# Mixture-of-experts feed-forward passes before and after multi-head attention

A Trainium2 kernel in raw Bass, and a series of changes to it. Each change is traced through the code, then its result is given.

Every engine runs `ffn(0)`, `attention()` and `ffn(1)` as its own instruction stream, and only semaphores order one stream against another. A feed-forward pass takes 32 turns over token pages. In each turn TensorE (PE) writes gate and up products to PSUM, ScalarE and VectorE (DVE) form the hidden rows, and GpSimd scatters the results to DRAM. Attention splits queries and keys into three bf16 parts, stores them to DRAM, reloads them as stacks, and works through 16 units of 8 chunks with 4 score tiles each. Row maxima for later blocks alternate between `pair[0]` and `pair[1]` (banks 0 to 3), weighted sums accumulate in `bank[6]`, and score, `o` and `m` tiles share banks 4, 5 and 7 in the order of `USERS`. `bank_free` makes PE wait for the user three turns back in that ring.

## The inputs

The reference program's inputs, by name, type and shape:

~~~text
L0_attn_x: float32 [2, 1024, 128]
L0_attn_W_qkv_v: float32 [32, 128]
L0_attn_W_qkv_u: float32 [384, 32]
L0_attn_W_o_v: float32 [32, 128]
L0_attn_W_o_u: float32 [128, 32]
L0_ffn_gate_w: float32 [128, 32]
L0_ffn_shared_gate_w: float32 [128, 256]
L0_ffn_shared_up_w: float32 [128, 256]
L0_ffn_shared_down_w: float32 [256, 128]
L0_ffn_routed_gate_w: float32 [32, 128, 256]
L0_ffn_routed_up_w: float32 [32, 128, 256]
L0_ffn_routed_down_w: float32 [32, 256, 128]
~~~

## The kernel

This version passes the check below. Parts that the changes do not touch are left out, as marked.

~~~python
from contextlib import ExitStack
import concourse.bass as bass
from concourse import mybir
F32 = mybir.dt.float32
BF16 = mybir.dt.bfloat16
I32 = mybir.dt.int32
U32 = mybir.dt.uint32
ALU = mybir.AluOpType
ACT = mybir.ActivationFunctionType
AX_X = mybir.AxisListType.X
P = 128
BANK = 512
TILES = 16
QUADS = TILES // 4
TOKENS = TILES * P
EXPERTS = 32
INNER = 256
WROW = 3 * INNER
PAGE = P // 2
TURNS = EXPERTS
SLOTS = 2 * TURNS * PAGE
assert (TOKENS - 1) // PAGE <= TURNS
ROW = P + 4
NOWHERE = 4 * TOKENS
EPS = 1e-5
RSQRT_SEED = 0x5F3759DF
TWO_BF16_ONES = 0x3F803F80
NEWTON_STEPS = 3
HEADS = 16
HD = 8
SEQ = 1024
GH = 4
GROUPS = 2 * HEADS // GH
UNITS = 2 * GROUPS
CHUNKS = SEQ // P
QW = 512
STEPS = CHUNKS * GH
AHEAD = 8
MBLOCKS = GH * QW // P
STACKS = GROUPS // 2
Q_OF_K = (3, 2, 1)
QK_ROWS = sum(Q_OF_K) * HD
M_ROWS = 3
HALF = P // 2
SCALE = float(HD) ** -0.5
HEAD_OF_STEP = (2, 3, 0, 1)
def max_block(s):
    low_high, pair_of_tile, tile = s % 2, s // 2 % 2, s // 4
    return 2 * low_high + pair_of_tile, tile
def blocks_beside(u, c):
    at = [MBLOCKS * (u + 1) + AHEAD + 2 * c + i for i in range(2)]
    return [j for j in at if j < MBLOCKS * UNITS]
SCORE_BANKS = (4, 5, 7)
O_CHUNK, M_CHUNK = 2, 5
def bank_users():
    users = [("m", 0)]
    for u in range(UNITS):
        for c in range(CHUNKS):
            users += [("score", STEPS * u + GH * c + k) for k in range(GH - 1)]
            if c == O_CHUNK and u:
                users.append(("o", u - 1))
            if c == M_CHUNK and u + 1 < UNITS:
                users.append(("m", u + 1))
            users.append(("score", STEPS * u + GH * c + GH - 1))
    return users + [("o", UNITS - 1)]
USERS = bank_users()
TURN_OF = {user: i for i, user in enumerate(USERS)}
class Tally:
    def __init__(self, sem):
        self.sem, self.base, self.n = sem, 0, 0
    def done(self, ins):
        ins.then_inc(self.sem, 1)
        self.n += 1
        return self.base + self.n
def ring_signals(n, j, r):
    tiles_per_ffn = len(range(r % 4, TURNS, 4))
    return 16 * n * tiles_per_ffn + 4 * (j - r % 4)
def at_least(eng, sem, value):
    if not isinstance(value, int) or value > 0:
        eng.wait_ge(sem, value)
def build(nc, x_in, w_qkv_v, w_qkv_ut, w_o_v, w_o_ut, gate_w, sh_gate, sh_up, sh_down, r_gate, r_up, r_down, out):
    x_view = x_in.rearrange("b (t p) h -> p (b t) h", p=P)
    out_view = out.rearrange("b (t p) h -> p (b t) h", p=P)
    with ExitStack() as ctx:
        def sb(name, shape, dt=F32):
            return ctx.enter_context(nc.sbuf_tensor(name, shape, dt))
        def sem(name):
            return ctx.enter_context(nc.semaphore(name))
        rows_dram = [nc.dram_tensor(f"rows{n}", (SLOTS, ROW), F32, kind="Internal").ap() for n in range(2)]
        y_dram = [nc.dram_tensor(f"y{n}", (TOKENS, P), F32, kind="Internal").ap() for n in range(2)]
        q_dram = nc.dram_tensor("q_parts", (3, P, 2 * SEQ), BF16, kind="Internal").ap()
        k_dram = nc.dram_tensor("k_parts", (3, 2 * P, SEQ), BF16, kind="Internal").ap()
        pair = [ctx.enter_context(nc.psum_tensor(f"pair{i}", [P, 2 * BANK], F32)) for i in range(2)]
        bank = [pair[i // 2][:, i % 2 * BANK:(i % 2 + 1) * BANK] for i in range(4)]
        bank += [ctx.enter_context(nc.psum_tensor(f"bank{i}", [P, BANK], F32))[:, :] for i in range(4, 8)]
        w_exp = sb("w_exp", [P, EXPERTS * WROW])
        w_sh = sb("w_sh", [P, WROW])
        gate_sb = sb("gate_sb", [P, EXPERTS])
# ... lines 99 to 239 left out
        yT_ready = sem("yT_ready")
        proj_ps = sem("proj_ps")
        proj_added = sem("proj_added")
        stored = sem("stored")
        xn_tile = lambda t: xn[:, t, 0:P]
        quad = lambda g: slice(4 * g, 4 * g + 4)
        part_stores = lambda i: 1 if i // 2 % 2 else 3
        ring_bank = lambda kind, i: bank[SCORE_BANKS[TURN_OF[kind, i] % 3]]
        m_of_heads = lambda a: a.rearrange("p (a j) -> p a j", a=2)
        mpart_of = lambda c: mpart[:, 0:3 * MBLOCKS].rearrange("p (a c j) -> p a c j", a=2, c=3)[:, :, c, :]
        v_bank = lambda i: bank[(2, 3, 6, 7)[i]]
        values_src = lambda i: v_bank(i).rearrange("p (c g h d) -> p g c h d", c=4, g=HEADS // GH, h=GH)
        values_dst = lambda i, g: v_all5[:, i // 2 * GH + g, 4 * (i % 2):4 * (i % 2) + 4, :, 0:HD]
        block = ctx.enter_context(nc.Block())
        @block.sync
        def _(sp):
            for g in range(QUADS):
                sp.dma_start(xres[:, quad(g), :], x_view[:, quad(g), :]).then_inc(x_loaded[g], 16)
            for dst, src in ((gate_sb[:, :], gate_w), (w_sh[:, 0:INNER], sh_gate), (w_sh[:, INNER:2 * INNER], sh_up),
                             (w_sh[:, 2 * INNER:].rearrange("p (c h) -> p c h", c=2), sh_down.rearrange("(c p) h -> p c h", p=P)),
                             (wv_sb[:, :], w_qkv_v), (wut_sb[:, :], w_qkv_ut), (wov_sb[:, :], w_o_v), (wout_sb[:, :], w_o_ut)):
                sp.dma_start(dst, src).then_inc(small_loaded, 16)
            sp.wait_ge(consts_ready, 1)
            sp.dma_start(rows_dram[0].rearrange("(j p) r -> p j r", p=P),
                         empty_row[:, :].unsqueeze(1).broadcast_to([P, TURNS, ROW])).then_inc(prefilled[0], 16)
            w3 = w_exp[:, :].rearrange("p (e w) -> p e w", w=WROW)
            step = EXPERTS // 4
            for e in range(0, EXPERTS, step):
                sp.dma_start(w3[:, e:e + step, 0:INNER], r_gate[e:e + step].rearrange("e h i -> h e i")).then_inc(experts_loaded, 16)
                sp.dma_start(w3[:, e:e + step, INNER:2 * INNER], r_up[e:e + step].rearrange("e h i -> h e i")).then_inc(experts_loaded, 16)
                for c in range(2):
                    sp.dma_start(w3[:, e:e + step, 2 * INNER + c * P:2 * INNER + (c + 1) * P],
                                 r_down[e:e + step, c * P:(c + 1) * P, :].rearrange("e p h -> p e h")).then_inc(experts_loaded, 16)
            def ffn(n):
                sp.wait_ge(scattered, 16 * TILES * (n + 1))
                def load(j, r):
                    at_least(sp, xeT_ps, n * TURNS + j - 3)
                    at_least(sp, ids_done, n * TURNS + j - 3)
                    sp.dma_start(xe[r][:, :], rows_dram[n].rearrange("(s q) r -> s q r", s=2)[:, bass.ds(j * PAGE, PAGE), :]).then_inc(xe_loaded[r], 16)
                    if n == 0:
                        sp.dma_start(rows_dram[1][bass.ds(j * P, P), :], empty_row[:, :]).then_inc(prefilled[1], 16)
                for r in range(4):
                    load(r, r)
# ... lines 283 to 285 left out
                for i in range(4):
                    sp.wait_ge(y_stored[i], ring_signals(n + 1, i, i))
                y_view = y_dram[n].rearrange("(t p) h -> p t h", p=P)
                for g in range(QUADS):
                    sp.dma_start(y_back[:, quad(g), :], y_view[:, quad(g), :]).then_inc(y_loaded[g], 16)
            def attention():
                def store_parts(i):
                    b, half = i // 4, i % 2
                    sp.wait_ge(part2_sb, i + 1)
                    if i // 2 % 2:
                        sp.dma_start(k_dram[:, b * P:(b + 1) * P, half * QW:(half + 1) * QW].rearrange("c p t -> p c t"),
                                     part_sb[i % 4]).then_inc(parts_stored[i % 4], 16)
                    else:
                        for c in range(3):
                            dst = q_dram[c, b * HALF:(b + 1) * HALF, half * 2 * QW:(half + 1) * 2 * QW]
                            sp.dma_start(dst.rearrange("r (h t) -> r h t", t=QW), part_sb[i % 4][:, c, :])\
                                .then_inc(parts_stored[i % 4], 16)
                def load_stacks(g):
                    r = g % STACKS
                    for a in range(2):
                        row = HALF * a
                        for part, n in enumerate(Q_OF_K):
                            rows = slice(row, row + n * HD)
                            row += n * HD
                            q = q_dram[0:n, (2 * g + a) * HD:(2 * g + a + 1) * HD, :]
                            k = k_dram[part, (2 * g + a) * 2 * HD:(2 * g + a + 1) * 2 * HD, :].rearrange("(d l) t -> d (l t)", l=2)
                            sp.dma_start(q_stack[r][rows, :, :, :].rearrange("p a l t -> p (a l t)"), q).then_inc(stack_loaded[r], 16)
                            sp.dma_start(k_stack[r][rows, :, :].rearrange("p l t -> p (l t)"),
                                         k.unsqueeze(0).broadcast_to([n, HD, 2 * SEQ])).then_inc(stack_loaded[r], 16)
                def load_m(u):
                    r, half = u // 2 % STACKS, u % 2
                    sp.wait_ge(mT_ready, u + 1)
                    for a in range(2):
                        row = HALF * a + QK_ROWS
                        dst = q_stack[r][row:row + M_ROWS, half, :, :].rearrange("o l t -> o (l t)")
                        src = mT[a * 3 * MBLOCKS // 2:(a + 1) * 3 * MBLOCKS // 2, :]
                        sp.dma_start(dst, src).then_inc(m_loaded[half], 16)
                for i in range(4):
                    store_parts(i)
                sp.wait_ge(stacks_cleared, 1)
                for i in range(4):
                    sp.wait_ge(parts_stored[i], 16 * part_stores(i))
                load_stacks(0)
                load_stacks(1)
                for i in range(4, 8):
                    store_parts(i)
                load_stacks(2)
                load_m(0)
                load_stacks(3)
                for i in range(4):
                    sp.wait_ge(parts_stored[i], 32 * part_stores(i))
                for u in range(1, UNITS):
                    load_m(u)
                    done = (u - 1) // 2
                    if u % 2 and 1 <= done <= STACKS:
                        sp.wait_ge(pv_done, CHUNKS * 2 * done)
                        load_stacks(STACKS + done - 1)
            ffn(0)
            attention()
            ffn(1)
            for g in range(QUADS):
                sp.wait_ge(out_ready, g + 1)
                sp.dma_start(out_view[:, quad(g), :], xres[:, quad(g), :]).then_inc(stored, 16)
            sp.wait_ge(stored, 16 * QUADS)
        @block.gpsimd
        def _(pool):
# ... lines 352 to 372 left out
            def clear_stacks():
                pool.wait_ge(xn_ready, QUADS)
                pool.wait_ge(pool_own, own.done(nc.gpsimd.memset(v_all[:, :, :], 1.0)))
                for i in range(STACKS):
                    for top in (HALF // 2, HALF + HALF // 2):
                        w = own.done(nc.gpsimd.memset(k_stack[i][top:top + HALF // 2, :, :].bitcast(I32), TWO_BF16_ONES))
                        pool.wait_ge(pool_own, w)
                pool.sem_inc(stacks_cleared, 1)
# ... lines 381 to 388 left out
                def store(j, r):
                    pool.wait_ge(y_done, n * TURNS + j + 1)
                    pool.sem_inc(stores_begun, 1)
                    nc.gpsimd.indirect_dma_start(
                        y_dram[n], bass.IndirectOffsetOnAxis(slot_token[:, r:r + 1].bitcast(U32), 0),
                        yb[r % 4][:, :], None, bounds_check=TOKENS - 1, oob_is_err=False).then_inc(y_stored[r % 4], 16)
# ... lines 395 to 403 left out
                def values(g, r):
                    src = v_all[:, g, :].rearrange("p (c h d) -> p c h d", c=CHUNKS, h=GH)
                    nc.gpsimd.tensor_copy(v_grp[r][:, :, :, 0:HD + 1], src).then_inc(vgrp_ready, 1)
# ... lines 407 to 417 left out
                def rest(i):
                    pool.wait_ge(part0_sb, i + 1)
                    nc.gpsimd.tensor_tensor(rest_sb[i % 2], rest_sb[i % 2], part_sb[i % 4][:, 0, :],
                                            ALU.subtract).then_inc(rest_pool_ready, 1)
                def part2(i):
                    pool.wait_ge(part1_sb, i + 1)
                    nc.gpsimd.tensor_tensor(part_sb[i % 4][:, 2, :], rest_sb[i % 2], part_sb[i % 4][:, 1, :],
                                            ALU.subtract).then_inc(part2_sb, 1)
# ... lines 426 to 448 left out
        def _(act):
            def xnT_out(use, g, b):
                act.wait_ge(xnT_ps, use * QUADS + g + 1)
                nc.scalar.activation(xnT[:, g * BANK:(g + 1) * BANK], b, ACT.Copy).then_inc(xnT_ready, 1)
            def transposed(use, first=0, last=QUADS):
                act.wait_ge(rstd_ready, (1, 2 + first // 2, 4)[use])
                for g in range(first, last + 1):
                    if g < last:
                        t = 4 * g + 3
                        nc.scalar.activation(xn_tile(t), xres[:, t, :], ACT.Identity, scale=rstd[:, t:t + 1],
                                             bias=shift[:, t:t + 1]).then_inc(xn_act_ready, 1)
                    if g > first:
                        xnT_out(use, g - 1, bank[(g - 1) % 2])
            def ffn(n):
# ... lines 463 to 470 left out
                def x_out(j, r):
                    act.wait_ge(xeT_ps, base + j + 1)
                    at_least(act, gu_ps, base + j - 1)
                    nc.scalar.activation(xeT[r % 2][:, :], bank[5 + r % 2][:, 0:P], ACT.Copy).then_inc(xeT_sb, 1)
                def silu(j, r):
                    act.wait_ge(gu_ps, base + j + 1)
                    at_least(act, h_done, base + j - 1)
                    nc.scalar.activation(silu_sb[r % 2][:, 0:INNER], bank[r % 2][:, 0:INNER], ACT.Silu).then_inc(silu_done, 1)
                def y_out(j, r):
                    act.wait_ge(y_ps, base + j + 1)
                    at_least(act, y_stored[r % 4], ring_signals(n, j, r))
                    nc.scalar.activation(yb[r % 4][:, :], bank[(4, 7)[r % 2]][:, 0:P], ACT.Copy).then_inc(y_done, 1)
                act.wait_ge(shh_sb, 8 * (n + 1))
                x_out(0, 0)
                def turn(j, r):
                    if not isinstance(j, int) or j + 1 < TURNS:
                        x_out(j + 1, r + 1)
                    silu(j, r)
                    if not isinstance(j, int) or j >= 3:
                        y_out(j - 3, r + 5)
# ... lines 491 to 499 left out
            def attention():
                act.wait_ge(weights_ps, 1)
                for part in range(2):
                    nc.scalar.activation(w_qkv[:, part * P:(part + 1) * P].rearrange("p (g d l) -> p g l d", g=HEADS // 2, l=2),
# ... lines 504 to 507 left out
                def part0(i):
                    act.wait_ge(qk_ps, i + 1)
                    if i >= 4:
                        act.wait_ge(parts_stored[i % 4], 16 * part_stores(i))
                        act.wait_ge(part2_sb, i - 1)
                        nc.scalar.activation(rest_sb[i % 2], bank[4 + i % 4][:, :], ACT.Copy)
                    nc.scalar.activation(part_sb[i % 4][:, 0, :], bank[4 + i % 4][:, :], ACT.Copy).then_inc(part0_sb, 1)
                def part1(i):
                    if i < 4:
                        act.wait_ge(rest_ready, i + 1)
                    else:
                        act.wait_ge(rest_pool_ready, i - 3)
                    nc.scalar.activation(part_sb[i % 4][:, 1, :], rest_sb[i % 2], ACT.Copy).then_inc(part1_sb, 1)
                part0(0)
                for i in range(1, 4):
                    part0(i)
                    part1(i - 1)
                part1(3)
                transposed(1, 2, 4)
                for i in (4, 6):
                    part0(i)
                    part0(i + 1)
                    part1(i)
                    part1(i + 1)
                act.wait_ge(stacks_cleared, 1)
                for i in range(2, 4):
                    act.wait_ge(v_ps, i + 1)
                    src = values_src(i)
                    for g in range(HEADS // GH):
                        ins = nc.scalar.activation(values_dst(i, g), src[:, g], ACT.Copy)
                    ins.then_inc(v_act_sb, 1)
                def m_out(u):
                    act.wait_ge(mT_ps, u + 1)
                    at_least(act, m_loaded[(u - 1) % 2], 32 * ((u + 1) // 2))
                    nc.scalar.activation(mT[:, :], ring_bank("m", u)[0:3 * MBLOCKS, 0:P // 2].bitcast(BF16), ACT.Copy).then_inc(mT_ready, 1)
                def yT_out(g):
                    act.wait_ge(yT_ps, g + 1)
                    nc.scalar.activation(xnT[:, g * BANK:(g + 1) * BANK], bank[3], ACT.Copy).then_inc(yT_ready, 1)
                def unit(u):
                    turns_left = UNITS - u
                    for c in range(CHUNKS):
                        for k in range(GH):
                            i = c * GH + k
                            act.wait_ge(score_ps, STEPS * u + i + 1)
                            at_least(act, pv_done, CHUNKS * u + c - 1)
                            nc.scalar.activation(prob[c % 2 * GH + HEAD_OF_STEP[k]], ring_bank("score", STEPS * u + i), ACT.Exp,
                                                 scale=SCALE).then_inc(prob_ready, 1)
                            if i == 2 and u:
                                sums_out(u - 1)
                            if i == GH * M_CHUNK + 2 and turns_left > 1:
                                m_out(u + 1)
                            if turns_left == 2 and i == 28:
                                yT_out(0)
                            if turns_left == 1 and i in (0, 16):
                                yT_out({0: 1, 16: 2}[i])
                            if turns_left == 1 and i in (24, 28):
                                xnT_out(2, {24: 0, 28: 1}[i], bank[3])
                def sums_out(u):
                    act.wait_ge(pv_done, CHUNKS * (u + 1))
                    at_least(act, o_ps, u)
                    nc.scalar.activation(oT[:, :], bank[6], ACT.Copy).then_inc(oT_ready, 1)
                m_out(0)
                nc.scalar.activation(escore[:, :], top[:, :], ACT.Exp)
                for i in range(4):
                    act.wait_ge(parts_stored[i], 32 * part_stores(i))
                for u in range(UNITS):
                    unit(u)
# ... lines 575 to 581 left out
        def _(dve):
            own = Tally(dve_own)
            def after(ins):
                dve.wait_ge(dve_own, own.done(ins))
            def add_projection(g):
                rows = xres[:, quad(g), :]
                dve.wait_ge(proj_ps, g + 1)
                return nc.vector.tensor_tensor(rows, rows, bank[0].rearrange("p (t h) -> p t h", h=P), ALU.add)\
                    .then_inc(proj_added, 1)
            def statistics(first, last):
                for t in range(4 * first, 4 * last):
                    ins = nc.vector.bn_stats(stats[:, t, :], xres[:, t, :])
                after(ins)
                for t in range(4 * first, 4 * last):
                    ins = nc.vector.bn_aggr(mv[:, t, :], stats[:, t, :])
                after(ins)
            def inverse_std(first, last):
                tiles = slice(4 * first, 4 * last)
                v, r, h = var[:, tiles], rstd[:, tiles], newton[:, tiles]
# ... lines 601 to 603 left out
                for _ in range(NEWTON_STEPS):
                    after(nc.vector.scalar_tensor_tensor(out=h, in0=r, scalar=-0.5, in1=r, op0=ALU.mult, op1=ALU.mult))
                    after(nc.vector.tensor_tensor(h, h, v, ALU.mult))
                    after(nc.vector.scalar_tensor_tensor(out=r, in0=h, scalar=1.5, in1=r, op0=ALU.add, op1=ALU.mult))
            def rows(g, n):
                for t in range(4 * g, 4 * g + n):
                    ins = nc.vector.tensor_scalar(xn_tile(t), xres[:, t, :], mv[:, t, 0:1], rstd[:, t:t + 1],
                                                  ALU.subtract, ALU.mult)
                ins.then_inc(xn_ready, 1)
# ... lines 613 to 654 left out
                def sh_product(i):
                    dve.wait_ge(shsilu_sb, 8 * n + i + 1)
                    at_least(dve, shy_ps, 4 * n + i // 2 - 1)
                    nc.vector.tensor_tensor(h_sh[i // 2 % 2][i % 2], bank[1 + 5 * (i % 2)][:, :], silu_sb[i % 2],
                                            ALU.mult).then_inc(shh_sb, 1)
                def sh_add(q):
                    dve.wait_ge(shy_ps, 4 * n + q + 1)
                    nc.vector.scalar_tensor_tensor(out=xres[:, quad(q), :], in0=bank[7].rearrange("p (t h) -> p t h", h=P),
                                                   scalar=0.5, in1=xres[:, quad(q), :], op0=ALU.mult, op1=ALU.add)\
                        .then_inc(shy_added, 1)
# ... lines 665 to 703 left out
                def hT_out(j, r):
                    dve.wait_ge(hT_ps, base + j + 1)
                    at_least(dve, y_ps, base + j - 1)
                    nc.vector.tensor_copy(hT_sb[r % 2], bank[2 + r % 2][:, 0:INNER]).then_inc(hT_done, 1)
                def product(j, r):
                    dve.wait_ge(silu_done, base + j + 1)
                    at_least(dve, hT_ps, base + j - 1)
                    nc.vector.tensor_tensor(h_sb[r % 2], bank[r % 2][:, INNER:2 * INNER], silu_sb[r % 2][:, 0:INNER],
                                            ALU.mult).then_inc(h_done, 1)
                def ids(j, r):
                    dve.wait_ge(xe_loaded[r % 4], ring_signals(n, j, r) + 16)
                    at_least(dve, y_stored[r % 4], ring_signals(n, j, r) - 16)
                    nc.vector.tensor_copy(slot_token[:, r % 8:r % 8 + 1], xe[r % 4][:, P:P + 1].bitcast(I32)).then_inc(ids_done, 1)
                def turn(j, r):
                    product(j, r)
                    if not isinstance(j, int) or j >= 2:
                        hT_out(j - 2, r)
                    if not isinstance(j, int) or j + 1 < TURNS:
                        ids(j + 1, r + 1)
# ... lines 723 to 732 left out
            def attention():
                normalize(1, 0, 2)
                for i in range(4):
                    dve.wait_ge(part0_sb, i + 1)
                    at_least(dve, part2_sb, i - 1)
                    nc.vector.tensor_tensor(rest_sb[i % 2], bank[4 + i % 4][:, :], part_sb[i % 4][:, 0, :],
                                            ALU.subtract).then_inc(rest_ready, 1)
                dve.wait_ge(stacks_cleared, 1)
                for i in range(2):
                    dve.wait_ge(v_ps, i + 1)
# ... lines 743 to 746 left out
                normalize(1, 2, 4)
                def row_max(j):
                    u, (h, t) = j // MBLOCKS, max_block(j % MBLOCKS)
                    dve.wait_ge(smax_ps, j + 1)
                    at_least(dve, mparts_ready, u - 1)
                    m = 4 * h + t
                    nc.vector.tensor_reduce(rowmax[u % 2][:, m:m + 1], pair[j % 2][:, :], AX_X, ALU.max).then_inc(smax_read, 1)
                def store_norm(u):
                    dve.wait_ge(o_ps, u + 1)
                    g, t0 = u // 2, 8 * (u // 8) + 4 * (u % 2)
                    o = ring_bank("o", u).rearrange("p (t h d) -> p t h d", t=4, h=GH)
                    after(nc.vector.reciprocal(rden[:, :, :], o[:, :, :, HD]))
                    at = g % STACKS * GH * HD
                    dst = xn[:, t0:t0 + 4, at:at + GH * HD].rearrange("p t (h d) -> p t h d", d=HD)
                    nc.vector.tensor_tensor(dst, o[:, :, :, 0:HD], rden[:, :, :].unsqueeze(3).broadcast_to([P, 4, GH, HD]),
                                            ALU.mult).then_inc(o_normed, 1)
                def unit(u):
                    for c in range(CHUNKS):
                        blocks = blocks_beside(u, c)
                        for j in blocks[0:1]:
                            row_max(j)
                        if c == O_CHUNK and 0 < u < UNITS - 1:
                            store_norm(u - 1)
                        for j in blocks[1:2]:
                            row_max(j)
                def residual(g):
                    add_projection(g)
                    dve.wait_ge(proj_added, g + 1)
                    statistics(g, g + 1)
                for j in range(MBLOCKS + AHEAD):
                    row_max(j)
# ... lines 778 to 794 left out
        def _(pe):
            pe.wait_ge(consts_ready, 2)
            def transpose_rows(use, g, b):
                pe.wait_ge(xn_ready, use * QUADS + g + 1)
                if use < 2:
                    pe.wait_ge(xn_act_ready, use * QUADS + g + 1)
                elif g == QUADS - 1:
                    pe.wait_ge(xn_act_ready, 2 * QUADS + 1)
                for t in range(4):
                    ins = nc.tensor.transpose(b[:, t * P:(t + 1) * P], xn_tile(4 * g + t), identf[:, :])
                ins.then_inc(xnT_ps, 1)
            def logits(n, g):
                if n == 0 and g == 0:
                    pe.wait_ge(small_loaded, 16 * 8)
                pe.wait_ge(xnT_ready, 2 * n * QUADS + g + 1)
                for t in range(4 * g, 4 * g + 4):
                    ins = nc.tensor.matmul(bank[2][:, t * EXPERTS:(t + 1) * EXPERTS], xnT[:, t * P:(t + 1) * P], gate_sb[:, :],
                                           start=True, stop=True)
                if g == QUADS - 1:
                    ins.then_inc(logits_ready, 1)
            def ffn(n):
                if n == 0:
                    for g in range(QUADS):
                        at_least(pe, xnT_ready, g - 1)
                        transpose_rows(0, g, bank[g % 2])
                        if g:
                            logits(0, g - 1)
                else:
                    pe.wait_ge(proj_ps, QUADS)
                    for _ in range(6):
                        nc.tensor.matmul(bank[1], identf[:, :], w_sh[:, 0:BANK], start=True, stop=True)
                    transpose_rows(2, QUADS - 1, bank[1])
                logits(n, QUADS - 1)
                def sh_up(i):
                    q, c = i // 2, i % 2
                    at_least(pe, shh_sb, 8 * n + i - 1)
                    for part, b in ((0, bank[5 * c]), (INNER, bank[1 + 5 * c])):
                        ins = nc.tensor.matmul(b[:, :], w_sh[:, part + c * P:part + (c + 1) * P], xnT[:, q * BANK:(q + 1) * BANK],
                                               start=True, stop=True)
                    ins.then_inc(shg_ps, 1)
# ... lines 835 to 856 left out
                pe.wait_ge(eid_ready, n + 1)
                nc.tensor.matmul(bank[4][0:1, P:2 * P], eid[:, :], identf[:, :], start=True, stop=True).then_inc(eid_row, 1)
                sh_up(4)
                sh_up(5)
# ... lines 861 to 866 left out
                def x_transpose(j, r):
                    pe.wait_ge(xe_loaded[r % 4], ring_signals(n, j, r) + 16)
                    at_least(pe, xeT_sb, base + j - 1)
                    nc.tensor.transpose(bank[5 + r % 2][:, 0:P], xe[r % 4][:, 0:P], identf[:, :]).then_inc(xeT_ps, 1)
                def weights_of(j, count):
                    _, starts = nc.values_load_multi_w_load_instructions(
                        woff[0:1, bass.ds(j, count)], engines=(mybir.EngineType.PE,), min_val=0, max_val=(EXPERTS - 1) * WROW,
                        skip_runtime_bounds_check_because="VectorE takes the minimum of the expert's number and the last one's")
                    return starts
                def gate_up(j, r, e):
                    pe.wait_ge(xeT_sb, base + j + 1)
                    at_least(pe, h_done, base + j - 1)
                    nc.tensor.matmul(bank[r % 2][0:PAGE, :], xeT[r % 2][:, 0:PAGE], w_exp[:, bass.ds(e, 2 * INNER)],
                                     start=True, stop=True)
                    nc.tensor.matmul(bank[r % 2][PAGE:P, :], xeT[r % 2][:, PAGE:P], w_exp[:, j * WROW:j * WROW + 2 * INNER],
                                     start=True, stop=True).then_inc(gu_ps, 1)
                def h_transpose(j, r):
                    pe.wait_ge(h_done, base + j + 1)
                    at_least(pe, hT_done, base + j - 1)
                    for c in range(2):
                        ins = nc.tensor.transpose(bank[2 + r % 2][:, c * P:(c + 1) * P], h_sb[r % 2][:, c * P:(c + 1) * P], identf[:, :])
                    ins.then_inc(hT_ps, 1)
# ... lines 889 to 901 left out
                def turn(j, e_down, e_next):
                    if j >= 2:
                        h_transpose(j - 2, j - 2)
                    if j + 2 < TURNS:
                        x_transpose(j + 2, j + 2)
                    if j >= 3:
                        down(j - 3, j - 3, e_down)
                    gate_up(j + 1, j + 1, e_next)
# ... lines 910 to 921 left out
                        h_transpose(j + 1, j + 1)
                    down(j, j, e[j - TURNS + 12])
            def attention():
                pe.wait_ge(y_done, TURNS)
                nc.tensor.matmul(bank[7][:, 0:3 * P], wv_sb[:, :], wut_sb[:, :], start=True, stop=True)
                nc.tensor.matmul(bank[7][:, 3 * P:4 * P], wov_sb[:, :], wout_sb[:, :], start=True, stop=True).then_inc(weights_ps, 1)
                def keep_busy(count):
                    for _ in range(count):
                        nc.tensor.matmul(bank[1], identf[:, :], w_sh[:, 0:BANK], start=True, stop=True)
                def sequence_rows(b):
                    for g in (2 * b, 2 * b + 1):
                        at_least(pe, xnT_ready, QUADS + g - 1)
                        transpose_rows(1, g, bank[g % 2])
                def project_qk(i):
                    b, qk, half = i // 4, i // 2 % 2, i % 2
                    pe.wait_ge(xnT_ready, QUADS + 2 * b + half + 1)
                    at_least(pe, rest_ready, i - 3)
                    nc.tensor.matmul(bank[4 + i % 4][:, :], w_qkv[:, qk * P:(qk + 1) * P],
                                     xnT[:, (2 * b + half) * BANK:(2 * b + half + 1) * BANK], start=True, stop=True).then_inc(qk_ps, 1)
                def project_v(i):
                    for c in range(4):
                        t = 4 * i + c
                        ins = nc.tensor.matmul(v_bank(i)[:, c * P:(c + 1) * P], xnT[:, t * P:(t + 1) * P],
                                               w_qkv[:, 2 * P:3 * P], start=True, stop=True)
                    ins.then_inc(v_ps, 1)
                pe.wait_ge(y_loaded[0], 16)
                keep_busy(7)
                sequence_rows(0)
                pe.wait_ge(weights_sb, 1)
                for i in range(4):
                    project_qk(i)
                project_v(0)
                project_v(1)
                sequence_rows(1)
                for i in range(4, 8):
                    project_qk(i)
                pe.wait_ge(v_sb, 2)
                def bank_free(kind, i):
                    turn = TURN_OF[kind, i] - 3
                    if turn < 0:
                        return
                    kind, i = USERS[turn]
                    if kind == "score":
                        pe.wait_ge(prob_ready, i + 1)
                    elif kind == "o":
                        pe.wait_ge(o_normed, i + 1)
                    else:
                        pe.wait_ge(mT_ready, i + 1)
                def max_scores(j, part):
                    u, (h, t) = j // MBLOCKS, max_block(j % MBLOCKS)
                    g, half, a, l = u // 2, u % 2, h // 2, h % 2
                    rows, r = slice(HALF * a, HALF * a + QK_ROWS), g % STACKS
                    if part == 0:
                        if j % (2 * MBLOCKS) == 0:
                            pe.wait_ge(stack_loaded[r], 16 * 12 * (g // STACKS + 1))
                        at_least(pe, smax_read, j - 1)
                    ins = nc.tensor.matmul(pair[j % 2][:, part * BANK:(part + 1) * BANK], q_stack[r][rows, half, l, t * P:(t + 1) * P],
                                           k_stack[r][rows, l, part * BANK:(part + 1) * BANK], start=True, stop=True)
                    if part == 1:
                        ins.then_inc(smax_ps, 1)
                def scores(u, c, k):
                    h, r, half = HEAD_OF_STEP[k], u // 2 % STACKS, u % 2
                    a, l = h // 2, h % 2
                    rows = slice(HALF * a, HALF * a + QK_ROWS + M_ROWS)
                    i = STEPS * u + GH * c + k
                    bank_free("score", i)
                    nc.tensor.matmul(ring_bank("score", i), k_stack[r][rows, l, c * P:(c + 1) * P],
                                     q_stack[r][rows, half, l, :], start=True, stop=True).then_inc(score_ps, 1)
                def weigh(u, c):
                    pe.wait_ge(prob_ready, STEPS * u + GH * (c + 1))
                    if c == 0:
                        at_least(pe, oT_ready, u)
                    for h in range(GH):
                        ins = nc.tensor.matmul(bank[6][32 * h:32 * (h + 1), :], v_grp[u // 2 % 2][:, c, h, :], prob[c % 2 * GH + h],
                                               start=(c == 0), stop=(c == CHUNKS - 1))
                    ins.then_inc(pv_done, 1)
                def o_transpose(u):
                    pe.wait_ge(oT_ready, u + 1)
                    bank_free("o", u)
                    for t in range(4):
                        ins = nc.tensor.transpose(ring_bank("o", u)[:, t * P:(t + 1) * P], oT[:, t * P:(t + 1) * P], identf[:, :])
                    ins.then_inc(o_ps, 1)
                def m_transpose(u):
                    pe.wait_ge(mparts_ready, u + 1)
                    bank_free("m", u)
                    nc.tensor.transpose(ring_bank("m", u)[:, 0:P // 2].bitcast(BF16), mpart[:, :], identb[:, :]).then_inc(mT_ps, 1)
                def out_transpose(g):
                    if g >= 2:
                        pe.wait_ge(o_normed, UNITS - QUADS + g + 1)
                    pe.wait_ge(smax_read, UNITS * MBLOCKS)
                    at_least(pe, yT_ready, g)
                    if g == QUADS - 1:
                        pe.wait_ge(xnT_ready, 2 * QUADS + g)
                    for t in range(4):
                        ins = nc.tensor.transpose(bank[3][:, t * P:(t + 1) * P], xn_tile(4 * g + t), identf[:, :])
                    ins.then_inc(yT_ps, 1)
                def project_out(g):
                    pe.wait_ge(yT_ready, g + 1)
                    at_least(pe, proj_added, g)
                    for t in range(4):
                        at = (4 * g + t) * P
                        ins = nc.tensor.matmul(bank[0][:, t * P:(t + 1) * P], xnT[:, at:at + P], w_out[:, :], start=True, stop=True)
                    ins.then_inc(proj_ps, 1)
                def next_norm(g):
                    at_least(pe, yT_ready, QUADS - 1)
                    pe.wait_ge(xnT_ready, 2 * QUADS + g)
                    transpose_rows(2, g, bank[3])
                beside = {(2, 6): [(out_transpose, 0)], (2, 7): [(project_out, 0), (out_transpose, 1)],
                          (1, 0): [(project_out, 1)], (1, 3): [(out_transpose, 2)], (1, 4): [(project_out, 2)],
                          (1, 5): [(next_norm, 0)], (1, 6): [(next_norm, 1)], (1, 7): [(next_norm, 2)]}
                def unit(u):
                    if u % 2 == 0:
                        pe.wait_ge(vgrp_ready, u // 2 + 1)
                    pe.wait_ge(m_loaded[u % 2], 32 * (u // 2 + 1))
                    for c in range(CHUNKS):
                        blocks = blocks_beside(u, c)
                        for part in range(2):
                            for j in blocks[0:1]:
                                max_scores(j, part)
                            scores(u, c, part)
                        scores(u, c, 2)
                        if c:
                            weigh(u, c - 1)
                        elif u:
                            weigh(u - 1, CHUNKS - 1)
                        if c == O_CHUNK and u:
                            o_transpose(u - 1)
                        if c == M_CHUNK and u + 1 < UNITS:
                            m_transpose(u + 1)
                        for j in blocks[1:2]:
                            max_scores(j, 0)
                        scores(u, c, 3)
                        for j in blocks[1:2]:
                            max_scores(j, 1)
                        for work, quad_done in beside.get((UNITS - u, c), ()):
                            work(quad_done)
                for j in range(MBLOCKS):
                    for part in range(2):
                        max_scores(j, part)
                    if j in (8, 9):
                        pe.wait_ge(part0_sb, j - 1)
                        project_v(j - 6)
                pe.wait_ge(v_act_sb, 2)
                for j in range(MBLOCKS, MBLOCKS + AHEAD):
                    for part in range(2):
                        max_scores(j, part)
                    if j == MBLOCKS + 2:
                        m_transpose(0)
                for u in range(UNITS):
                    unit(u)
                weigh(UNITS - 1, CHUNKS - 1)
                logits(1, 0)
                o_transpose(UNITS - 1)
                logits(1, 1)
                out_transpose(QUADS - 1)
                project_out(QUADS - 1)
                logits(1, 2)
# ... lines 1079 to 1081 left out
_ORDER = ["x", "w_qkv_v", "w_qkv_ut", "w_o_v", "w_o_ut", "gate_w", "sh_gate", "sh_up", "sh_down", "r_gate", "r_up", "r_down"]
def kernel(L0_attn_x, L0_attn_W_qkv_v, L0_attn_W_qkv_u, L0_attn_W_o_v, L0_attn_W_o_u, L0_ffn_gate_w,
# ... lines 1084 to 1093 left out
    for name, a in zip(_ORDER, arrays):
        a = np.ascontiguousarray(a)
        given[f"in_{name}"] = a
        args.append(nc.dram_tensor(f"in_{name}", a.shape, mybir.dt.from_np(a.dtype), kind="ExternalInput").ap())
    out = nc.dram_tensor("out", given["in_x"].shape, F32, kind="ExternalOutput").ap()
# ... lines 1099 to 1101 left out
~~~

## The check

Each version is built for the chip and then run in the instruction-level simulator with its race detector on. The run must end, and the outputs must be finite and agree with the reference within bounds. A version can fail by a data race (a PSUM bank conflict among them), a semaphore race, a deadlock, NaN or inf, wrong values, a read of memory that it has not written, or a refusal by the build. The simulator fills memory that was never written with NaN and refuses most reads of bytes that still belong to an earlier tile.

## Change 1, to the kernel above

~~~diff
--- before.py
+++ after.py
@@ -56,12 +56,11 @@
     users = [("m", 0)]
     for u in range(UNITS):
         for c in range(CHUNKS):
-            users += [("score", STEPS * u + GH * c + k) for k in range(GH - 1)]
+            users += [("score", STEPS * u + GH * c + k) for k in range(GH)]
             if c == O_CHUNK and u:
                 users.append(("o", u - 1))
             if c == M_CHUNK and u + 1 < UNITS:
                 users.append(("m", u + 1))
-            users.append(("score", STEPS * u + GH * c + GH - 1))
     return users + [("o", UNITS - 1)]
 USERS = bank_users()
 TURN_OF = {user: i for i, user in enumerate(USERS)}
@@ -554,7 +553,7 @@
                                                  scale=SCALE).then_inc(prob_ready, 1)
                             if i == 2 and u:
                                 sums_out(u - 1)
-                            if i == GH * M_CHUNK + 2 and turns_left > 1:
+                            if i == GH * M_CHUNK + 4 and turns_left > 1:
                                 m_out(u + 1)
                             if turns_left == 2 and i == 28:
                                 yT_out(0)
@@ -820,9 +819,6 @@
                         if g:
                             logits(0, g - 1)
                 else:
-                    pe.wait_ge(proj_ps, QUADS)
-                    for _ in range(6):
-                        nc.tensor.matmul(bank[1], identf[:, :], w_sh[:, 0:BANK], start=True, stop=True)
                     transpose_rows(2, QUADS - 1, bank[1])
                 logits(n, QUADS - 1)
                 def sh_up(i):
@@ -944,8 +940,6 @@
                         ins = nc.tensor.matmul(v_bank(i)[:, c * P:(c + 1) * P], xnT[:, t * P:(t + 1) * P],
                                                w_qkv[:, 2 * P:3 * P], start=True, stop=True)
                     ins.then_inc(v_ps, 1)
-                pe.wait_ge(y_loaded[0], 16)
-                keep_busy(7)
                 sequence_rows(0)
                 pe.wait_ge(weights_sb, 1)
                 for i in range(4):
@@ -1033,13 +1027,15 @@
                     if u % 2 == 0:
                         pe.wait_ge(vgrp_ready, u // 2 + 1)
                     pe.wait_ge(m_loaded[u % 2], 32 * (u // 2 + 1))
+                    def beside_scores(blocks, c, first):
+                        for part in range(2):
+                            for j in blocks:
+                                max_scores(j, part)
+                            scores(u, c, first + part)
                     for c in range(CHUNKS):
                         blocks = blocks_beside(u, c)
-                        for part in range(2):
-                            for j in blocks[0:1]:
-                                max_scores(j, part)
-                            scores(u, c, part)
-                        scores(u, c, 2)
+                        beside_scores(blocks[0:1], c, 0)
+                        beside_scores(blocks[1:2], c, 2)
                         if c:
                             weigh(u, c - 1)
                         elif u:
@@ -1048,11 +1044,6 @@
                             o_transpose(u - 1)
                         if c == M_CHUNK and u + 1 < UNITS:
                             m_transpose(u + 1)
-                        for j in blocks[1:2]:
-                            max_scores(j, 0)
-                        scores(u, c, 3)
-                        for j in blocks[1:2]:
-                            max_scores(j, 1)
                         for work, quad_done in beside.get((UNITS - u, c), ()):
                             work(quad_done)
                 for j in range(MBLOCKS):
~~~

The change places all four scores of a chunk ahead of `o` and `m` in `USERS` and in PE's order, moves `m_out` two steps later, and drops dummy matmuls with their `y_loaded[0]` and `proj_ps` waits. Two things are to be checked: whether `bank_free`, `m_transpose` and `m_out` never wait in a circle, and whether `transpose_rows` writes `bank[1]` only after its last reader.

From chunk 5 into chunk 6 `USERS` now reads scores 20 to 23, m, scores 24 to 27, which is also PE's order. Three turns back, m waits for the exponential of 21, score 24 for 22, score 25 for 23, and score 26 for m's `mT_ready`. ScalarE calls `m_out(u + 1)` after step 24. It needs `m_transpose(u + 1)`, issued before score 24, and the `m_loaded` count that PE already awaited on entering `unit(u)`. The last max block of unit u+1 is issued in chunk 3. In chunk 3 score 14 waits for `o_normed`; `store_norm(u - 1)` needs `o_transpose(u - 1)`, issued after score 11. Each of these waits points to earlier work.

In attention, turn 31 of `ffn(0)` last used `bank[1]`. `product` waits for `silu_done`, and `h_transpose` makes PE wait for `h_done` 32, so both readers are finished. Quad 3 waits for `xnT_ready` 6, after `xnT_out` of quad 1. Before `ffn(1)`, `out_transpose` awaits `smax_read` 256, which covers every `row_max`. The removed waits concerned a DMA and PE's own `proj_ps`, and no engine read the dummies.

Verdict: it passes the check.

Result: the version passed the check.

## Change 2, to the kernel above

~~~diff
--- before.py
+++ after.py
@@ -820,9 +820,6 @@
                         if g:
                             logits(0, g - 1)
                 else:
-                    pe.wait_ge(proj_ps, QUADS)
-                    for _ in range(6):
-                        nc.tensor.matmul(bank[1], identf[:, :], w_sh[:, 0:BANK], start=True, stop=True)
                     transpose_rows(2, QUADS - 1, bank[1])
                 logits(n, QUADS - 1)
                 def sh_up(i):
~~~

The change removes, at the start of PE's second `ffn`, the wait on `proj_ps` and six dummy matmuls into `bank[1]`. Two things are to be checked: whether `sh_up` writes `bank[0]` only after `add_projection` has read the last projection there, and whether the waits inside `transpose_rows` order its writes of `bank[1]` after every `row_max` read of `pair[0]`.

Before `sh_up(0)` of the second `ffn`, PE runs `transpose_rows(2, QUADS - 1, bank[1])`, which waits for `xn_ready` 12 and `xn_act_ready` 9, and `logits(1, 3)`, which waits for `xnT_ready` 12. The tiles behind these signals are quad 3 of `xn`, normalised from `xres` with that quad's statistics. `normalize(2)` calls `add_projection(3)`, whose read of `bank[0]` raises `proj_added` to 4, and waits for that value before `statistics(3, 4)`. The read is therefore complete before those tiles exist. The removed wait was on `proj_ps`, which PE's own `project_out` raises, so it said nothing about VectorE's read.

`bank[1]` is the upper half of `pair[0]`, which `row_max` reads for even j. `transpose_rows` has no wait on `smax_read`, but every earlier `out_transpose` on PE holds `pe.wait_ge(smax_read, UNITS * MBLOCKS)`. That is 256, one per `row_max`, so all those reads are finished. The six dummies wrote `bank[1]` for no reader. `sh_up(0)` rewrites it only after the `xnT_ready` 12 wait, when ScalarE has copied the transposes out.

Verdict: it passes the check.

Result: the version passed the check.

## Change 3, on top of change 1

~~~diff
--- before.py
+++ after.py
@@ -42,6 +42,7 @@
 QK_ROWS = sum(Q_OF_K) * HD
 M_ROWS = 3
 HALF = P // 2
+DRAM_GAP = 32
 SCALE = float(HD) ** -0.5
 HEAD_OF_STEP = (2, 3, 0, 1)
 def max_block(s):
@@ -87,8 +88,8 @@
             return ctx.enter_context(nc.semaphore(name))
         rows_dram = [nc.dram_tensor(f"rows{n}", (SLOTS, ROW), F32, kind="Internal").ap() for n in range(2)]
         y_dram = [nc.dram_tensor(f"y{n}", (TOKENS, P), F32, kind="Internal").ap() for n in range(2)]
-        q_dram = nc.dram_tensor("q_parts", (3, P, 2 * SEQ), BF16, kind="Internal").ap()
-        k_dram = nc.dram_tensor("k_parts", (3, 2 * P, SEQ), BF16, kind="Internal").ap()
+        q_dram = nc.dram_tensor("q_parts", (3, P, 4, QW + DRAM_GAP), BF16, kind="Internal").ap()
+        k_dram = nc.dram_tensor("k_parts", (3, 2 * P, 2, QW + DRAM_GAP), BF16, kind="Internal").ap()
         pair = [ctx.enter_context(nc.psum_tensor(f"pair{i}", [P, 2 * BANK], F32)) for i in range(2)]
         bank = [pair[i // 2][:, i % 2 * BANK:(i % 2 + 1) * BANK] for i in range(4)]
         bank += [ctx.enter_context(nc.psum_tensor(f"bank{i}", [P, BANK], F32))[:, :] for i in range(4, 8)]
@@ -242,13 +243,24 @@
         stored = sem("stored")
         xn_tile = lambda t: xn[:, t, 0:P]
         quad = lambda g: slice(4 * g, 4 * g + 4)
-        part_stores = lambda i: 1 if i // 2 % 2 else 3
+        part_stores = lambda i: 3 if i // 2 % 2 else 1
         ring_bank = lambda kind, i: bank[SCORE_BANKS[TURN_OF[kind, i] % 3]]
         m_of_heads = lambda a: a.rearrange("p (a j) -> p a j", a=2)
         mpart_of = lambda c: mpart[:, 0:3 * MBLOCKS].rearrange("p (a c j) -> p a c j", a=2, c=3)[:, :, c, :]
         v_bank = lambda i: bank[(2, 3, 6, 7)[i]]
         values_src = lambda i: v_bank(i).rearrange("p (c g h d) -> p g c h d", c=4, g=HEADS // GH, h=GH)
         values_dst = lambda i, g: v_all5[:, i // 2 * GH + g, 4 * (i % 2):4 * (i % 2) + 4, :, 0:HD]
+        def stack_loads(queue, g, a):
+            r, row = g % STACKS, HALF * a
+            for part, n in enumerate(Q_OF_K):
+                rows = slice(row, row + n * HD)
+                row += n * HD
+                q = q_dram[0:n, (2 * g + a) * HD:(2 * g + a + 1) * HD, :, 0:QW].rearrange("n d x t -> (n d) x t") if n == 1 else \
+                    q_dram[0:n, (2 * g + a) * HD:(2 * g + a + 1) * HD, :, 0:QW]
+                queue.dma_start(q_stack[r][rows, :, :, :].rearrange("p a l t -> p (a l) t"), q).then_inc(stack_loaded[r], 16)
+                k = k_dram[part, (2 * g + a) * 2 * HD:(2 * g + a + 1) * 2 * HD, :, 0:QW].rearrange("(d l) x t -> d (l x) t", l=2)
+                queue.dma_start(k_stack[r][rows, :, :].rearrange("p l (x t) -> p (l x) t", t=QW),
+                                k.unsqueeze(0).broadcast_to([n, HD, 4, QW])).then_inc(stack_loaded[r], 16)
         block = ctx.enter_context(nc.Block())
         @block.sync
         def _(sp):
@@ -291,26 +303,17 @@
                 def store_parts(i):
                     b, half = i // 4, i % 2
                     sp.wait_ge(part2_sb, i + 1)
-                    if i // 2 % 2:
-                        sp.dma_start(k_dram[:, b * P:(b + 1) * P, half * QW:(half + 1) * QW].rearrange("c p t -> p c t"),
+                    if i // 2 % 2 == 0:
+                        sp.dma_start(k_dram[:, b * P:(b + 1) * P, half, 0:QW].rearrange("c p t -> p c t"),
                                      part_sb[i % 4]).then_inc(parts_stored[i % 4], 16)
                     else:
                         for c in range(3):
-                            dst = q_dram[c, b * HALF:(b + 1) * HALF, half * 2 * QW:(half + 1) * 2 * QW]
-                            sp.dma_start(dst.rearrange("r (h t) -> r h t", t=QW), part_sb[i % 4][:, c, :])\
+                            dst = q_dram[c, b * HALF:(b + 1) * HALF, 2 * half:2 * half + 2, 0:QW]
+                            sp.dma_start(dst, part_sb[i % 4][:, c, :])\
                                 .then_inc(parts_stored[i % 4], 16)
-                def load_stacks(g):
-                    r = g % STACKS
-                    for a in range(2):
-                        row = HALF * a
-                        for part, n in enumerate(Q_OF_K):
-                            rows = slice(row, row + n * HD)
-                            row += n * HD
-                            q = q_dram[0:n, (2 * g + a) * HD:(2 * g + a + 1) * HD, :]
-                            k = k_dram[part, (2 * g + a) * 2 * HD:(2 * g + a + 1) * 2 * HD, :].rearrange("(d l) t -> d (l t)", l=2)
-                            sp.dma_start(q_stack[r][rows, :, :, :].rearrange("p a l t -> p (a l t)"), q).then_inc(stack_loaded[r], 16)
-                            sp.dma_start(k_stack[r][rows, :, :].rearrange("p l t -> p (l t)"),
-                                         k.unsqueeze(0).broadcast_to([n, HD, 2 * SEQ])).then_inc(stack_loaded[r], 16)
+                def load_stacks(g, halves=(0, 1)):
+                    for a in halves:
+                        stack_loads(nc.sync, g, a)
                 def load_m(u):
                     r, half = u // 2 % STACKS, u % 2
                     sp.wait_ge(mT_ready, u + 1)
@@ -324,7 +327,7 @@
                 sp.wait_ge(stacks_cleared, 1)
                 for i in range(4):
                     sp.wait_ge(parts_stored[i], 16 * part_stores(i))
-                load_stacks(0)
+                load_stacks(0, halves=(0,))
                 load_stacks(1)
                 for i in range(4, 8):
                     store_parts(i)
@@ -522,6 +525,10 @@
                     part0(i)
                     part1(i - 1)
                 part1(3)
+                act.wait_ge(stacks_cleared, 1)
+                for i in range(4):
+                    act.wait_ge(parts_stored[i], 16 * part_stores(i))
+                stack_loads(nc.scalar, 0, 1)
                 transposed(1, 2, 4)
                 for i in (4, 6):
                     part0(i)
@@ -921,15 +928,12 @@
                 pe.wait_ge(y_done, TURNS)
                 nc.tensor.matmul(bank[7][:, 0:3 * P], wv_sb[:, :], wut_sb[:, :], start=True, stop=True)
                 nc.tensor.matmul(bank[7][:, 3 * P:4 * P], wov_sb[:, :], wout_sb[:, :], start=True, stop=True).then_inc(weights_ps, 1)
-                def keep_busy(count):
-                    for _ in range(count):
-                        nc.tensor.matmul(bank[1], identf[:, :], w_sh[:, 0:BANK], start=True, stop=True)
                 def sequence_rows(b):
                     for g in (2 * b, 2 * b + 1):
                         at_least(pe, xnT_ready, QUADS + g - 1)
                         transpose_rows(1, g, bank[g % 2])
                 def project_qk(i):
-                    b, qk, half = i // 4, i // 2 % 2, i % 2
+                    b, qk, half = i // 4, 1 - i // 2 % 2, i % 2
                     pe.wait_ge(xnT_ready, QUADS + 2 * b + half + 1)
                     at_least(pe, rest_ready, i - 3)
                     nc.tensor.matmul(bank[4 + i % 4][:, :], w_qkv[:, qk * P:(qk + 1) * P],
~~~

The change pads `q_dram` and `k_dram` rows, projects keys before queries, and issues half of group 0's stack loads from ScalarE's queue. Two things are to be checked: whether `part_stores` gives the number of DMAs that `store_parts` issues for each `i`, and whether both queues' loads start only after those stores land and together bring `stack_loaded[0]` to the awaited count.

`store_parts` issues one DMA when `i // 2 % 2 == 0` (keys, all three parts together) and three otherwise (queries, one per c). `part_stores` gives 1 for i = 0, 1, 4, 5 and 3 for i = 2, 3, 6, 7. `project_qk` agrees: `1 - i // 2 % 2` picks the key columns first. Stores and loads both take `0:QW` of each padded row, so the unwritten gap is never read.

Before loading, the sync queue and ScalarE each wait for `stacks_cleared` 1 and for `parts_stored` 16, 16, 48, 48, the full counts of the first four stores. Those come from `project_qk(0)` to `project_qk(3)`, which use quads 0 and 1. ScalarE has issued its `part1(3)` before it waits and holds back `transposed(1, 2, 4)` and what follows it, which they do not need. So no circle forms.

One half of group 0 takes 3 × 2 DMAs, or 96. Sync loads rows 0 to 47 and ScalarE rows 64 to 111, disjoint bytes. Together they reach 192, exactly PE's `16 * 12`, so that count means all twelve have landed.

Verdict: it passes the check.

Result: the version passed the check.

## Change 4, on top of change 3

~~~diff
--- before.py
+++ after.py
@@ -327,7 +327,7 @@
                 sp.wait_ge(stacks_cleared, 1)
                 for i in range(4):
                     sp.wait_ge(parts_stored[i], 16 * part_stores(i))
-                load_stacks(0, halves=(0,))
+                load_stacks(0)
                 load_stacks(1)
                 for i in range(4, 8):
                     store_parts(i)
@@ -951,8 +951,7 @@
                 project_v(0)
                 project_v(1)
                 sequence_rows(1)
-                for i in range(4, 8):
-                    project_qk(i)
+                pe.wait_ge(xnT_ready, 2 * QUADS)
                 pe.wait_ge(v_sb, 2)
                 def bank_free(kind, i):
                     turn = TURN_OF[kind, i] - 3
@@ -1053,9 +1052,11 @@
                 for j in range(MBLOCKS):
                     for part in range(2):
                         max_scores(j, part)
-                    if j in (8, 9):
-                        pe.wait_ge(part0_sb, j - 1)
-                        project_v(j - 6)
+                    if 2 <= j < 6:
+                        project_qk(j + 2)
+                    if j in (11, 12):
+                        pe.wait_ge(part0_sb, j - 4)
+                        project_v(j - 9)
                 pe.wait_ge(v_act_sb, 2)
                 for j in range(MBLOCKS, MBLOCKS + AHEAD):
                     for part in range(2):
~~~

The change makes the sync queue call `load_stacks(0)` with its default halves, moves the later `project_qk` calls into the first `max_scores` loop, and shifts the `project_v` calls in that loop from j = 8 and 9 to j = 11 and 12. Two things are to be checked: whether `project_v` writes `bank[6]` and `bank[7]` only after `part0` has read them, and whether `stack_loaded[0]` reaches each awaited value only when all loads for that group have landed.

`project_qk(6)` and `project_qk(7)` fill `bank[6]` and `bank[7]`. PE waits for `part0_sb` 7 at j = 11 and 8 at j = 12 before `project_v(2)` and `project_v(3)` reuse them. `part0` makes ScalarE's last PSUM reads there, so this place holds.

ScalarE's stream still holds `stack_loads(nc.scalar, 0, 1)`. On sync, `load_stacks(0)` now uses `halves=(0, 1)`, so a = 1 is loaded there too. Its first DMA has row = 64 and n = 3, so both queues write `q_stack[0]` partitions 64 to 87. For these loads each queue waits for `stacks_cleared` and the four `parts_stored` counts; neither waits for `stack_loaded[0]`. The Trainium skill's page "DMA: Bandwidth & Descriptors" leaves a completion semaphore as the only order between two DMAs, and none stands between these writes.

The count is a second fault. Group 0 now adds 18 × 16 = 288 against the awaited 192. Group 4's wait of 384 is then met after 96 of its own 192, so PE can read a half-loaded stack. The overlapping writes are met first, because group 4's loads wait for `pv_done` 16.

Verdict: it fails with a data race.

Result: the version failed with a data race.

~~~text
RaceCondition: Single-core race (core 0)
WRITE(q_stack0) without proper synchronization with prior op WRITE(q_stack0) that updates stack_loaded0 to 32, but this WRITE only waited on stack_loaded0 >= 0. Both are SDMA packets (numbered per (queue, engine) ring, over the whole run, in the order their producers registered them): prior is packets on HWDGE queue of Activation (qActDynamicHW) engines 0,1,2 (#0 on engine 0); current is packets on HWDGE queue of SP (qSPDynamicHW) engines 0,1,2 (#111 on engine 0): different DMA queues, and nothing but a waited semaphore orders packets across queues. Remedy: wait the earlier DMA's semaphore bef [cut]
[cut]
~~~

## Change 5, on top of change 1

~~~diff
--- before.py
+++ after.py
@@ -34,6 +34,8 @@
 UNITS = 2 * GROUPS
 CHUNKS = SEQ // P
 QW = 512
+PARTS = 2
+WEIGHED = QW // PARTS
 STEPS = CHUNKS * GH
 AHEAD = 8
 MBLOCKS = GH * QW // P
@@ -762,12 +764,10 @@
                 def unit(u):
                     for c in range(CHUNKS):
                         blocks = blocks_beside(u, c)
-                        for j in blocks[0:1]:
+                        for j in blocks:
                             row_max(j)
                         if c == O_CHUNK and 0 < u < UNITS - 1:
                             store_norm(u - 1)
-                        for j in blocks[1:2]:
-                            row_max(j)
                 def residual(g):
                     add_projection(g)
                     dve.wait_ge(proj_added, g + 1)
@@ -921,9 +921,6 @@
                 pe.wait_ge(y_done, TURNS)
                 nc.tensor.matmul(bank[7][:, 0:3 * P], wv_sb[:, :], wut_sb[:, :], start=True, stop=True)
                 nc.tensor.matmul(bank[7][:, 3 * P:4 * P], wov_sb[:, :], wout_sb[:, :], start=True, stop=True).then_inc(weights_ps, 1)
-                def keep_busy(count):
-                    for _ in range(count):
-                        nc.tensor.matmul(bank[1], identf[:, :], w_sh[:, 0:BANK], start=True, stop=True)
                 def sequence_rows(b):
                     for g in (2 * b, 2 * b + 1):
                         at_least(pe, xnT_ready, QUADS + g - 1)
@@ -981,14 +978,18 @@
                     bank_free("score", i)
                     nc.tensor.matmul(ring_bank("score", i), k_stack[r][rows, l, c * P:(c + 1) * P],
                                      q_stack[r][rows, half, l, :], start=True, stop=True).then_inc(score_ps, 1)
-                def weigh(u, c):
-                    pe.wait_ge(prob_ready, STEPS * u + GH * (c + 1))
-                    if c == 0:
-                        at_least(pe, oT_ready, u)
+                def weigh(u, c, w):
+                    cols = slice(w * WEIGHED, (w + 1) * WEIGHED)
+                    if w == 0:
+                        pe.wait_ge(prob_ready, STEPS * u + GH * (c + 1))
+                        if c == 0:
+                            at_least(pe, oT_ready, u)
                     for h in range(GH):
-                        ins = nc.tensor.matmul(bank[6][32 * h:32 * (h + 1), :], v_grp[u // 2 % 2][:, c, h, :], prob[c % 2 * GH + h],
-                                               start=(c == 0), stop=(c == CHUNKS - 1))
-                    ins.then_inc(pv_done, 1)
+                        ins = nc.tensor.matmul(bank[6][32 * h:32 * (h + 1), cols], v_grp[u // 2 % 2][:, c, h, :],
+                                               prob[c % 2 * GH + h][:, cols], start=(c == 0 and w == 0),
+                                               stop=(c == CHUNKS - 1 and w == PARTS - 1))
+                    if w == PARTS - 1:
+                        ins.then_inc(pv_done, 1)
                 def o_transpose(u):
                     pe.wait_ge(oT_ready, u + 1)
                     bank_free("o", u)
@@ -1027,19 +1028,19 @@
                     if u % 2 == 0:
                         pe.wait_ge(vgrp_ready, u // 2 + 1)
                     pe.wait_ge(m_loaded[u % 2], 32 * (u // 2 + 1))
-                    def beside_scores(blocks, c, first):
-                        for part in range(2):
-                            for j in blocks:
-                                max_scores(j, part)
-                            scores(u, c, first + part)
                     for c in range(CHUNKS):
                         blocks = blocks_beside(u, c)
-                        beside_scores(blocks[0:1], c, 0)
-                        beside_scores(blocks[1:2], c, 2)
-                        if c:
-                            weigh(u, c - 1)
-                        elif u:
-                            weigh(u - 1, CHUNKS - 1)
+                        weighed = (u, c - 1) if c else (u - 1, CHUNKS - 1)
+                        for w in range(PARTS):
+                            for part in range(2):
+                                for j in blocks[w:w + 1]:
+                                    max_scores(j, part)
+                                scores(u, c, 2 * w + part)
+                            if c != 1 and weighed[0] >= 0:
+                                weigh(*weighed, w)
+                        if c == 1:
+                            for w in range(PARTS):
+                                weigh(*weighed, w)
                         if c == O_CHUNK and u:
                             o_transpose(u - 1)
                         if c == M_CHUNK and u + 1 < UNITS:
@@ -1060,7 +1061,8 @@
                         m_transpose(0)
                 for u in range(UNITS):
                     unit(u)
-                weigh(UNITS - 1, CHUNKS - 1)
+                for w in range(PARTS):
+                    weigh(UNITS - 1, CHUNKS - 1, w)
                 logits(1, 0)
                 o_transpose(UNITS - 1)
                 logits(1, 1)
~~~

The change splits `weigh` into two column halves placed between score pairs, and has VectorE run both `row_max` calls before `store_norm`. Two things are to be checked: whether the second half's first matmul, issued without `start`, overwrites rather than adds to old sums in `bank[6]`, and whether `pv_done`, `oT_ready` and `o_normed` are always reached without a circular wait.

`weigh(u, 0, 0)` issues its four matmuls with `start`, on columns 0 to 255, one per 32-partition quadrant of `bank[6]`. The Trainium skill's page "PSUM — Partial Sum Buffer" says that such a matmul clears the written bits of the whole 2 KiB bank in its quadrant. PE's matmuls complete in program order, so `weigh(u, 0, 1)` finds columns 256 to 511 clear and overwrites the last unit's sums; chunks 1 to 7 then add.

`pv_done` rises only after the second half. `weigh(u - 1, 7, 1)` follows score 3, which waits for exponential 0. ScalarE runs `sums_out(u - 1)` after exponential 2, so `pv_done` 8u is reachable. `weigh(u, 0, 0)` follows score 7 and waits for `oT_ready` u from that copy. Score 7 needs exponential 4, which needs the same 8u.

In chunk 2 VectorE runs both `row_max` calls, whose blocks PE issues before `o_transpose(u - 1)`, and then `store_norm`, which needs only `o_ps`. Score 14 awaits `o_normed`; the block issued just before it needs no `row_max` later than chunk 2's. None of these waits returns to its own start.

Verdict: it passes the check.

Result: the version passed the check.
